# A change to a kernel

A Trainium2 kernel in Tile. Each change is traced through the code before it is run; then its result is given, and at the end why.

## The reference

~~~python
import numpy as np
import jax
import jax.numpy as jnp
def _softmax(x, axis=-1):
    return jax.nn.softmax(x, axis=axis)
def _gelu(x):
    return jax.nn.gelu(x, approximate=True)
def _silu(x):
    return jax.nn.silu(x)
def _sigmoid(x):
    return jax.nn.sigmoid(x)
def _layernorm(x, axis=-1, eps=1e-05):
    m = jnp.mean(x, axis=axis, keepdims=True)
    v = jnp.var(x, axis=axis, keepdims=True)
    return (x - m) / jnp.sqrt(v + eps)
def _scatter_add(tgt, idx, src, axis=0):
    return tgt.at[idx].add(src)
def _segment_sum(src, seg, n):
    return jax.ops.segment_sum(src, seg, n)
kernel_name = 'mk_adaln_ffn_d1_seqx_r2_a35757'
def setup_inputs(seed: int=0):
    np.random.seed(seed)
    _w = jnp.asarray
    def _rec_inputs():
        import jax
        import jax.numpy as jnp
        _rk = jax.random.key(seed)
        x = 0.5 + 0.2887 * jax.random.normal(jax.random.fold_in(_rk, 1), (8, 1024, 512), jnp.float32)
        _lenS = 1024 - jax.random.randint(jax.random.fold_in(_rk, 7), (8,), 0, max(1, 1024 // 4) + 1, jnp.int32)
        _lenS2 = 1024 - jax.random.randint(jax.random.fold_in(_rk, 8), (8,), 0, max(1, 1024 // 4) + 1, jnp.int32)
        condB_zX = jax.random.uniform(jax.random.fold_in(_rk, 11), (8,), jnp.float32, 0.0, 0.983423)
        condB_zY = jax.random.uniform(jax.random.fold_in(_rk, 12), (8,), jnp.float32, 0.0, 0.979075)
        condB_zR = jax.random.uniform(jax.random.fold_in(_rk, 13), (8,), jnp.float32, 0.0, 0.9968)
        return (x, condB_zX, condB_zY, condB_zR)
    x, condB_zX, condB_zY, condB_zR = _rec_inputs()
    def _L0_cond_setup():
        import jax, jax.numpy as jnp
        import numpy as np
        key = jax.random.key(seed)
        k1, k2, k3, k4 = jax.random.split(key, 4)
        B, H, W = (64, 512, 512)
        return {'y': jax.random.uniform(k1, (B, H, W), dtype=jnp.float32), 'zX': jax.random.uniform(k2, (B, 1), dtype=jnp.float32), 'zY': jax.random.uniform(k3, (B, 1), dtype=jnp.float32), 'zR': jax.random.uniform(k4, (B, 1), dtype=jnp.float32), 'dx': 1, 'dy': 1}
    _L0_cond_all = _L0_cond_setup()
    _L0_cond_in = {k: v for k, v in _L0_cond_all.items() if k in ()}
    del _L0_cond_all
    def _L0_ffn_setup():
        import jax, jax.numpy as jnp
        import numpy as np
        LORA_DIM = 16
        LORA_TOKEN_INDEX = 1
        B, S, D, H = (4, 1024, 512, 2048)
        key = jax.random.key(seed)
        ks = jax.random.split(key, 6)
        x = jax.random.normal(ks[0], (B, S, D), dtype=jnp.float32)
        W1 = jax.random.normal(ks[1], (H, D), dtype=jnp.float32) * 0.02
        b1 = jnp.zeros((H,), dtype=jnp.float32)
        W2 = jax.random.normal(ks[2], (D, H), dtype=jnp.float32) * 0.02
        b2 = jnp.zeros((D,), dtype=jnp.float32)
        scale = jnp.asarray(0.001, dtype=jnp.float32)
        return {'x': x, 'W1': W1, 'b1': b1, 'W2': W2, 'b2': b2, 'scale': scale}
    _L0_ffn_all = _L0_ffn_setup()
    _L0_ffn_in = {k: v for k, v in _L0_ffn_all.items() if k in ('W1', 'b1', 'W2', 'b2', 'scale')}
    del _L0_ffn_all
    return {'x': x, 'condB_zX': condB_zX, 'condB_zY': condB_zY, 'condB_zR': condB_zR, 'L0_ffn_W1': _L0_ffn_in['W1'], 'L0_ffn_b1': _L0_ffn_in['b1'], 'L0_ffn_W2': _L0_ffn_in['W2'], 'L0_ffn_b2': _L0_ffn_in['b2'], 'L0_ffn_scale': _L0_ffn_in['scale']}
def reference(x, condB_zX, condB_zY, condB_zR, L0_ffn_W1, L0_ffn_b1, L0_ffn_W2, L0_ffn_b2, L0_ffn_scale):
    import jax
    import jax.numpy as jnp
    def _L0_cond_ref(y, zX, zY, zR, dx, dy):
        import jax, jax.numpy as jnp
        import numpy as np
        yp_x = jnp.pad(y, ((0, 0), (0, 0), (1, 1)), mode='reflect')
        lap_x = (yp_x[:, :, :-2] - 2.0 * y + yp_x[:, :, 2:]) / (dx * dx)
        yp_y = jnp.pad(y, ((0, 0), (1, 1), (0, 0)), mode='reflect')
        lap_y = (yp_y[:, :-2, :] - 2.0 * y + yp_y[:, 2:, :]) / (dy * dy)
        du_dt = zX[:, :, None] * lap_x + zY[:, :, None] * lap_y + zR[:, :, None] * y * (1.0 - y)
        return du_dt
    def _L0_ffn_ref(x, W1, b1, W2, b2, scale):
        import jax, jax.numpy as jnp
        import numpy as np
        LORA_DIM = 16
        LORA_TOKEN_INDEX = 1
        B, S, D, H = (4, 1024, 512, 2048)
        Bx, Sx, Dx = x.shape
        Hx = W1.shape[0]
        lt = jax.lax.dynamic_slice_in_dim(x, LORA_TOKEN_INDEX, LORA_DIM, axis=1)
        even = lt[:, ::2, :]
        odd = lt[:, 1::2, :]
        m1 = (even[:, :4, :, None] * odd[:, :4, None, :]).reshape(Bx, Hx, Dx)
        m2 = (even[:, 4:, :, None] * odd[:, 4:, None, :]).reshape(Bx, Dx, Hx)
        h = jnp.einsum('bsd,hd->bsh', x, W1) + scale * jnp.einsum('bsd,bhd->bsh', x, m1) + b1
        h = jax.nn.gelu(h, approximate=False)
        out = jnp.einsum('bsh,oh->bso', h, W2) + scale * jnp.einsum('bsh,boh->bso', h, m2) + b2
        return out
    x = x + _L0_ffn_ref(_L0_cond_ref(x, condB_zX[:, None], condB_zY[:, None], condB_zR[:, None], 1, 1), L0_ffn_W1, L0_ffn_b1, L0_ffn_W2, L0_ffn_b2, L0_ffn_scale)
    return x
_drawn_inputs = setup_inputs
def setup_inputs(seed=0):
    import zlib
    import numpy as np
    out = dict(_drawn_inputs(seed))
    spreads = {'L0_ffn_b1': (0.0, 0.1), 'L0_ffn_b2': (0.0, 0.1)}
    factors = {'condB_zR': 3.461}
    for name, (base, spread) in spreads.items():
        noise = np.random.default_rng([zlib.crc32(name.encode()), seed]).standard_normal(out[name].shape)
        drawn = base * np.exp(spread * noise) if base else spread * noise
        out[name] = jnp.asarray(drawn.astype(out[name].dtype))
    for name, factor in factors.items():
        out[name] = (out[name] * factor).astype(out[name].dtype)
    return out
~~~

## The kernel

This version passes the check below.

~~~python
from contextlib import ExitStack
import concourse.bass as bass
import concourse.tile as tile
from concourse import mybir
from concourse._compat import with_exitstack
F32 = mybir.dt.float32
F32R = mybir.dt.float32r
AF = mybir.ActivationFunctionType
ALU = mybir.AluOpType
@with_exitstack
def kernel_body(
    ctx: ExitStack,
    tc: tile.TileContext,
    x: bass.AP,
    zx: bass.AP,
    zy: bass.AP,
    zr: bass.AP,
    w1: bass.AP,
    b1: bass.AP,
    w2: bass.AP,
    b2: bass.AP,
    scale: bass.AP,
    out: bass.AP,
):
    nc = tc.nc
    P = 128
    NB, S, D = x.shape
    H = w1.shape[0]
    NQ = H // D
    NT = 8 * NQ
    LA = 2
    const = ctx.enter_context(tc.tile_pool(name="const", bufs=1))
    xin = ctx.enter_context(tc.tile_pool(name="xin", bufs=1))
    tmp = ctx.enter_context(tc.tile_pool(name="tmp", bufs=6))
    stg = ctx.enter_context(tc.tile_pool(name="stg", bufs=5))
    ytp = ctx.enter_context(tc.tile_pool(name="ytp", bufs=2))
    ring = ctx.enter_context(tc.tile_pool(name="ring", bufs=4))
    gp = ctx.enter_context(tc.tile_pool(name="gp", bufs=3))
    ep = ctx.enter_context(tc.tile_pool(name="ep", bufs=2))
    accp = ctx.enter_context(tc.tile_pool(name="accp", bufs=2))
    ps_h = ctx.enter_context(tc.tile_pool(name="ps_h", bufs=4, space=bass.MemoryType.PSUM))
    ps_o = ctx.enter_context(tc.tile_pool(name="ps_o", bufs=1, space=bass.MemoryType.PSUM))
    w1b = const.tile([P, 4, NQ, 4, P], F32, name="w1b")
    w2b = const.tile([P, NQ, 4, D], F32, name="w2b")
    b2bc = const.tile([P, D], F32, name="b2bc")
    b1t = const.tile([P, 32], F32, name="b1t")
    zxs = const.tile([P, NB], F32, name="zxs")
    zys = const.tile([P, NB], F32, name="zys")
    zrs = const.tile([P, NB], F32, name="zrs")
    nzr = const.tile([P, NB], F32, name="nzr")
    k0s = const.tile([P, NB], F32, name="k0s")
    scl = const.tile([P, 1], F32, name="scl")
    xt = x.tensor
    ot = out.tensor
    def bcast(ap, n):
        return bass.AP(ap.tensor, 0, [[0, P], [1, n]])
    xtiles = {}
    def load_x(b, blk):
        X = xin.tile([P, 18, 130], F32, name="X")
        xtiles[b, blk] = X
        for g in range(4):
            c0 = 1 if g == 0 else 0
            c1 = 129 if g == 3 else 130
            col = 128 * g - 1 + c0
            lo, hi = 32 * g, 32 * g + 32
            row = S * b + 512 * blk - 1
            def src(r, npart, nrow, s0=0):
                off = (row + 16 * s0 + r) * D + col
                return bass.AP(xt, off, [[16 * D, npart], [D, nrow], [1, c1 - c0]])
            if b == 0 and blk == 0:
                nc.sync.dma_start(X[lo:hi, 1:18, c0:c1], src(1, 32, 17))
                nc.sync.dma_start(X[lo + 1 : hi, 0:1, c0:c1], src(0, 31, 1, 1))
            elif b == NB - 1 and blk == 1:
                nc.sync.dma_start(X[lo:hi, 0:17, c0:c1], src(0, 32, 17))
                nc.sync.dma_start(X[lo : hi - 1, 17:18, c0:c1], src(17, 31, 1))
            else:
                nc.sync.dma_start(X[lo:hi, :, c0:c1], src(0, 32, 18))
            if blk == 0:
                nc.gpsimd.tensor_copy(X[lo : lo + 1, 0, c0:c1], X[lo : lo + 1, 2, c0:c1])
            else:
                nc.sync.dma_start(
                    X[hi - 1 : hi, 17:18, c0:c1],
                    bass.AP(xt, (S * b + S - 2) * D + col, [[D, 1], [D, 1], [1, c1 - c0]]),
                )
        nc.gpsimd.tensor_copy(X[0:32, :, 0:1], X[0:32, :, 2:3])
        nc.gpsimd.tensor_copy(X[96:128, :, 129:130], X[96:128, :, 127:128])
    acc = {}
    def load_acc(b, blk):
        A = accp.tile([P, 4, D], F32, name="A")
        acc[b, blk] = A
        for jl in range(4):
            nc.sync.dma_start(
                A[32 * jl : 32 * jl + 32, :, :],
                bass.AP(xt, (S * b + 512 * blk + jl) * D, [[16 * D, 32], [4 * D, 4], [1, D]]),
            )
        for n in range(4):
            nc.gpsimd.tensor_tensor(A[:, n, :], A[:, n, :], b2bc, ALU.add)
    def store_acc(b, blk):
        A = acc.pop((b, blk))
        for jl in range(4):
            nc.sync.dma_start(
                bass.AP(ot, (S * b + 512 * blk + jl) * D, [[16 * D, 32], [4 * D, 4], [1, D]]),
                A[32 * jl : 32 * jl + 32, :, :],
            )
    def prep_w(q):
        A = accp.tile([P, 16, P], F32, name="A")
        B = accp.tile([P, 16, P], F32, name="A")
        for g in range(4):
            gs_ = slice(32 * g, 32 * g + 32)
            nc.sync.dma_start(
                A[gs_], bass.AP(w1.tensor, q * D * D + P * g, [[D, 32], [32 * D, 16], [1, P]])
            )
        for g in range(4):
            gs_ = slice(32 * g, 32 * g + 32)
            nc.sync.dma_start(
                B[gs_], bass.AP(w2.tensor, q * D + P * g, [[H, 32], [32 * H, 16], [1, P]])
            )
        for k in range(4):
            nc.vector.transpose(
                w1b[:, :, q, :, 32 * k : 32 * k + 32].rearrange("p d h c -> p h d c"),
                A[:, 4 * k : 4 * k + 4, :].rearrange("p h (d c) -> p h d c", d=4),
            )
        for k in range(4):
            nc.vector.transpose(
                w2b[:, q, :, P * k : P * k + P].rearrange("p f (k s) -> p k f s", k=4),
                B[:, 4 * k : 4 * k + 4, :].rearrange("p k (f c) -> p k f c", f=4),
            )
    stash = {}
    osc = {}
    stage = {}
    def chunk(b, blk, n):
        X = xtiles[b, blk]
        r = 4 * n + 1
        xc = X[:, r : r + 4, 1:129]
        ta = tmp.tile([P, 4, P], F32, name="t")
        tb = tmp.tile([P, 4, P], F32, name="t")
        tcc = tmp.tile([P, 4, P], F32, name="t")
        y = tmp.tile([P, 4, P], F32, name="t")
        nc.scalar.activation(
            tcc, xc, AF.Identity, bias=k0s[:, b : b + 1], scale=nzr[:, b : b + 1]
        )
        nc.vector.tensor_tensor(ta, X[:, r : r + 4, 0:128], X[:, r : r + 4, 2:130], ALU.add)
        nc.vector.tensor_tensor(
            tb, X[:, r - 1 : r + 3, 1:129], X[:, r + 1 : r + 5, 1:129], ALU.add
        )
        nc.vector.tensor_tensor(tcc, tcc, xc, ALU.mult)
        nc.vector.scalar_tensor_tensor(ta, ta, zxs[:, b : b + 1], tcc, ALU.mult, ALU.add)
        nc.vector.scalar_tensor_tensor(y, tb, zys[:, b : b + 1], ta, ALU.mult, ALU.add)
        st = stg.tile([P, 4, P], F32, name="st")
        stage[b, blk, n] = st
        nc.vector.transpose(
            st.rearrange("p f (j s) -> p j f s", j=4), y.rearrange("p j (f c) -> p j f c", f=4)
        )
        if blk == 0:
            if n == 0:
                stash[b] = ep.tile([P, 8, P], F32, name="stash")
                osc[b] = ep.tile([P, 4, 8], F32, name="osc")
            nc.scalar.activation(
                stash[b][:, 2 * n : 2 * n + 2, :], y[:, 1:4:2, :], AF.Copy, scale=scl[:, 0:1]
            )
            o = osc[b]
            if n == 0:
                nc.scalar.copy(o[:, :, 0:1], st[:, :, 64:65])
                nc.scalar.copy(o[:, :, 7:8], st[:, :, 1:2])
            else:
                nc.scalar.copy(o[:, :, 2 * n - 1 : 2 * n + 1], st[:, :, 0:65:64])
    yt = {}
    def split_y(b, blk, n):
        if n == 0:
            yt[b, blk] = (
                ytp.tile([P, 4, 512], F32R, name="yhi"),
                ytp.tile([P, 4, 512], F32R, name="ylo"),
            )
        yh, yl = yt[b, blk]
        st = stage.pop((b, blk, n))
        cs = slice(128 * n, 128 * n + 128)
        nc.scalar.copy(yh[:, :, cs], st)
        nc.vector.tensor_tensor(yl[:, :, cs], st, yh[:, :, cs].bitcast(F32), ALU.subtract)
    evs = {}
    def bcast_e(b, q):
        e1 = ep.tile([P, 4, P], F32, name="e1")
        e2 = ep.tile([P, 4, P], F32, name="e2")
        evs[b, q] = (e1, e2)
        sv = stash[b]
        for g in range(4):
            cs = slice(32 * g, 32 * g + 32)
            nc.gpsimd.partition_broadcast(
                e1[:, :, cs], sv[32 * g : 32 * g + 1, q, :].rearrange("p (f c) -> p f c", f=4)
            )
            nc.gpsimd.partition_broadcast(e2[:, :, cs], sv[32 * g : 32 * g + 1, 4:8, q::4])
    w1e = {}
    w2e = {}
    def split_w(name, eff):
        hi = ring.tile([P, 4, P], F32R, name=name + "h")
        lo = ring.tile([P, 4, P], F32R, name=name + "l")
        nc.scalar.copy(hi, eff)
        nc.vector.tensor_tensor(lo, eff, hi.bitcast(F32), ALU.subtract)
        return hi, lo
    def fold1(b, q, f):
        e1 = evs[b, q][0]
        o = osc[b]
        eff = tmp.tile([P, 4, P], F32, name="t")
        for fd in range(4):
            nc.vector.scalar_tensor_tensor(
                eff[:, fd, :], e1[:, f, :], o[:, fd, q : q + 1], w1b[:, fd, q, f, :],
                ALU.mult, ALU.add,
            )
        w1e[b, q, f] = split_w("w1", eff)
    def fold2(b, q, f):
        e2 = evs[b, q][1]
        o = osc[b]
        eff = tmp.tile([P, 4, P], F32, name="t")
        for t in range(4):
            nc.vector.scalar_tensor_tensor(
                eff[:, t, :], e2[:, t, :], o[:, f, 4 + t : 5 + t], w2b[:, q, f, P * t : P * t + P],
                ALU.mult, ALU.add,
            )
        w2e[b, q, f] = split_w("w2", eff)
    gs = {}
    def where(i):
        b, s = divmod(i, NT)
        return b, s // 8, (s // 4) % 2, s % 4
    def mm1(i):
        b, q, blk, f = where(i)
        wh, wl = w1e[b, q, f]
        yh, yl = yt[b, blk]
        h = ps_h.tile([P, 512], F32, name="h")
        for fd in range(4):
            for k, (w, y) in enumerate(((wh, yh), (wh, yl), (wl, yh))):
                nc.tensor.matmul(
                    h, w[:, fd, :], y[:, fd, :], start=fd == 0 and k == 0, stop=fd == 3 and k == 2
                )
        g = tmp.tile([P, 512], F32, name="t")
        gh = gp.tile([P, 512], F32R, name="gh")
        gl = gp.tile([P, 512], F32R, name="gl")
        nc.scalar.activation(g, h, AF.Gelu, bias=b1t[:, 4 * q + f : 4 * q + f + 1])
        nc.scalar.copy(gh, g)
        nc.vector.tensor_tensor(gl, g, gh.bitcast(F32), ALU.subtract)
        gs[i] = (gh, gl)
    pso = {}
    def mm2(i):
        b, q, blk, f = where(i)
        wh, wl = (w.rearrange("p t o -> p (t o)") for w in w2e[b, q, f])
        gh, gl = gs.pop(i)
        for n in range(4):
            if f == 0:
                pso[n] = ps_o.tile([P, D], F32, name=f"o{n}")
            cs = slice(128 * n, 128 * n + 128)
            for k, (g, w) in enumerate(((gh, wh), (gh, wl), (gl, wh))):
                nc.tensor.matmul(
                    pso[n], g[:, cs], w, start=f == 0 and k == 0, stop=f == 3 and k == 2
                )
        if f == 3:
            A = acc[b, blk]
            for n in range(4):
                nc.vector.tensor_tensor(A[:, n, :], pso[n], A[:, n, :], ALU.add)
            if q == NQ - 1:
                store_acc(b, blk)
    ev = {}
    def at(step, fn, *a):
        ev.setdefault(step, []).append((fn, a))
    first = -40
    for b in range(NB):
        B = NT * b
        if b == 0:
            for n in range(4):
                at(-26 + n, chunk, 0, 0, n)
            for n in range(4):
                at(-10, split_y, 0, 0, n)
            at(-12, bcast_e, 0, 0)
            for f in range(4):
                at(-8 + f, fold1, 0, 0, f)
                at(-8 + f, fold2, 0, 0, f)
        else:
            at(B - 28, load_x, b, 0)
            for n, s in enumerate((22, 21, 14, 13)):
                at(B - s, chunk, b, 0, n)
            for n in range(4):
                at(B - 5, split_y, b, 0, n)
        at(B - 12, load_x, b, 1)
        for n, s in enumerate((6, 5, 4, 3)):
            at(B - s, chunk, b, 1, n)
            at(B - (2, 2, 1, 0)[n], split_y, b, 1, n)
        for q in range(NQ):
            Q = B + 8 * q
            if Q == 0:
                continue
            at(Q - 6, bcast_e, b, q)
            for f in range(4):
                at(Q - 4 + f, fold1, b, q, f)
                at(Q - 2 + f, fold2, b, q, f)
        for blk in range(2):
            at(B + 4 * blk, load_acc, b, blk)
    for q in range(1, NQ):
        at(q - 4, prep_w, q)
    for dst, src in ((zxs, zx), (zys, zy), (zrs, zr)):
        nc.scalar.dma_start(dst, bcast(src, NB))
    nc.scalar.dma_start(scl, bcast(scale, 1))
    load_x(0, 0)
    nc.vector.tensor_scalar(nzr, zrs, -1.0, None, ALU.mult)
    nc.vector.scalar_tensor_tensor(k0s, zxs, -2.0, zrs, ALU.mult, ALU.add)
    nc.vector.scalar_tensor_tensor(k0s, zys, -2.0, k0s, ALU.mult, ALU.add)
    prep_w(0)
    b1r = const.tile([P, 32], F32, name="b1r")
    nc.gpsimd.memset(b1r, 0.0)
    for g in range(4):
        for q in range(NQ):
            lo = 32 * g + 4 * q
            nc.gpsimd.dma_start(
                b1r[lo : lo + 4, :],
                bass.AP(b1.tensor, D * q + P * g, [[32, 4], [1, 32]]),
            )
    nc.vector.transpose(b1t, b1r)
    nc.scalar.dma_start(b2bc, bcast(b2, D))
    N = NB * NT
    for i in range(first, N):
        if 0 <= i + LA < N:
            mm1(i + LA)
        if i >= 0:
            mm2(i)
        for fn, a in ev.get(i, ()):
            fn(*a)
_INS = [
    "x", "condB_zX", "condB_zY", "condB_zR",
    "L0_ffn_W1", "L0_ffn_b1", "L0_ffn_W2", "L0_ffn_b2", "L0_ffn_scale",
]
_OUTS = [((8, 1024, 512), "float32")]
def kernel(**inputs):
    import numpy as _np
    import concourse.bacc as _bacc
    import concourse.tile as _tile
    from concourse import mybir as _mybir
    from concourse.bass_utils import run_bass_kernel_spmd as _run
    nc = _bacc.Bacc("TRN2", target_bir_lowering=False, num_devices=1)
    arrays, args = {}, []
    for name in _INS:
        a = _np.ascontiguousarray(inputs[name])
        if a.ndim == 0:
            a = a.reshape(1)
        arrays[f"in_{name}_dram"] = a
        args.append(nc.dram_tensor(f"in_{name}_dram", a.shape, _mybir.dt.from_np(a.dtype), kind="ExternalInput").ap())
    for i, (shape, dtype) in enumerate(_OUTS):
        dt = _mybir.dt.from_np(_np.dtype(dtype))
        args.append(nc.dram_tensor(f"out_{i}_dram", shape, dt, kind="ExternalOutput").ap())
    with _tile.TileContext(nc) as tc:
        kernel_body(tc, *args)
    r = _run(nc, [arrays], core_ids=[0])
    got = tuple(r.results[0][f"out_{i}_dram"] for i in range(len(_OUTS)))
    return got[0]
~~~

## The check

Each version is built for the chip and then run in the instruction-level simulator with its race detector on. The run must end, and the outputs must be finite and agree with the reference within bounds. A version can fail by a data race, a semaphore race, a deadlock, NaN or inf, wrong values, a read of memory that it has not written, or a refusal by the build. The simulator fills memory that was never written with NaN and refuses most reads of bytes that still belong to an earlier tile. Tile gives a tile its slot at its first write; tiles of one tag take their slots in the order in which the code first writes them, while other ready work may be reordered; a deadlock over slots is found when the kernel is built. The race detector takes semaphore waits and drains, with what follows from them, as order. Queue order serves between TensorE's matmuls and transposes, except in the row-tile case below; on another engine it does not order a compute instruction's write after an earlier compute instruction's read, whatever the distance. It also counts as data races, when nothing orders them, two engines on one PSUM bank and 32-partition quadrant, reads included; two matmuls from different row tiles of one tiling mode into one bank and quadrant; and two Pool instructions in which different Q7 cores both read or both write the same 16 partitions, the cores being counted from each operand's start partition. A wait on an engine's compute instruction covers its earlier compute instructions. Most reads of SBUF or PSUM bytes last written under another tensor's name are refused, padding included.

## Change 1, to the kernel above

~~~diff
--- before.py
+++ after.py
@@ -3,6 +3,7 @@
 import concourse.tile as tile
 from concourse import mybir
 from concourse._compat import with_exitstack
+from concourse.masks import make_identity
 F32 = mybir.dt.float32
 F32R = mybir.dt.float32r
 AF = mybir.ActivationFunctionType
@@ -28,22 +29,39 @@
     H = w1.shape[0]
     NQ = H // D
     NT = 8 * NQ
-    LA = 2
+    LA = 3
+    ACTF = {1:1,2:1}
+    F1 = LA + 2
+    F2 = 3
+    FA = 2,3
+    FB = 2,3
+    X1 = (-1,0,1,2)
+    WE = 0
+    W1 = -1
+    W2 = 0
+    R23 = (0, 1)
+    CW = 4
+    EB = 7
+    CH0 = (18, 16, 14, 12)
+    CH1 = (9, 7, 5, 3)
+    SP0 = (5, 5, 5, 5)
+    SP1 = (2, 2, 1, 0)
     const = ctx.enter_context(tc.tile_pool(name="const", bufs=1))
     xin = ctx.enter_context(tc.tile_pool(name="xin", bufs=1))
-    tmp = ctx.enter_context(tc.tile_pool(name="tmp", bufs=6))
+    tmp = ctx.enter_context(tc.tile_pool(name="tmp", bufs=4))
     stg = ctx.enter_context(tc.tile_pool(name="stg", bufs=5))
     ytp = ctx.enter_context(tc.tile_pool(name="ytp", bufs=2))
     ring = ctx.enter_context(tc.tile_pool(name="ring", bufs=4))
-    gp = ctx.enter_context(tc.tile_pool(name="gp", bufs=3))
+    gp = ctx.enter_context(tc.tile_pool(name="gp", bufs=4))
     ep = ctx.enter_context(tc.tile_pool(name="ep", bufs=2))
     accp = ctx.enter_context(tc.tile_pool(name="accp", bufs=2))
     ps_h = ctx.enter_context(tc.tile_pool(name="ps_h", bufs=4, space=bass.MemoryType.PSUM))
     ps_o = ctx.enter_context(tc.tile_pool(name="ps_o", bufs=1, space=bass.MemoryType.PSUM))
-    w1b = const.tile([P, 4, NQ, 4, P], F32, name="w1b")
+    w1b = const.tile([P, NQ, 4, D], F32, name="w1b")
     w2b = const.tile([P, NQ, 4, D], F32, name="w2b")
+    ident = const.tile([P, P], F32, name="ident")
     b2bc = const.tile([P, D], F32, name="b2bc")
-    b1t = const.tile([P, 32], F32, name="b1t")
+    b1t = const.tile([P, NQ, 4], F32, name="b1t")
     zxs = const.tile([P, NB], F32, name="zxs")
     zys = const.tile([P, NB], F32, name="zys")
     zrs = const.tile([P, NB], F32, name="zrs")
@@ -55,35 +73,43 @@
     def bcast(ap, n):
         return bass.AP(ap.tensor, 0, [[0, P], [1, n]])
     xtiles = {}
-    def load_x(b, blk):
-        X = xin.tile([P, 18, 130], F32, name="X")
+    def load_x(b, blk, X=None, cuts=(0, 18), eng=nc.gpsimd):
+        if X is None:
+            X = xin.tile([P, 18, 130], F32, name="X")
         xtiles[b, blk] = X
-        for g in range(4):
-            c0 = 1 if g == 0 else 0
-            c1 = 129 if g == 3 else 130
-            col = 128 * g - 1 + c0
-            lo, hi = 32 * g, 32 * g + 32
-            row = S * b + 512 * blk - 1
-            def src(r, npart, nrow, s0=0):
-                off = (row + 16 * s0 + r) * D + col
-                return bass.AP(xt, off, [[16 * D, npart], [D, nrow], [1, c1 - c0]])
-            if b == 0 and blk == 0:
-                nc.sync.dma_start(X[lo:hi, 1:18, c0:c1], src(1, 32, 17))
-                nc.sync.dma_start(X[lo + 1 : hi, 0:1, c0:c1], src(0, 31, 1, 1))
-            elif b == NB - 1 and blk == 1:
-                nc.sync.dma_start(X[lo:hi, 0:17, c0:c1], src(0, 32, 17))
-                nc.sync.dma_start(X[lo : hi - 1, 17:18, c0:c1], src(17, 31, 1))
-            else:
-                nc.sync.dma_start(X[lo:hi, :, c0:c1], src(0, 32, 18))
-            if blk == 0:
-                nc.gpsimd.tensor_copy(X[lo : lo + 1, 0, c0:c1], X[lo : lo + 1, 2, c0:c1])
-            else:
-                nc.sync.dma_start(
-                    X[hi - 1 : hi, 17:18, c0:c1],
-                    bass.AP(xt, (S * b + S - 2) * D + col, [[D, 1], [D, 1], [1, c1 - c0]]),
-                )
-        nc.gpsimd.tensor_copy(X[0:32, :, 0:1], X[0:32, :, 2:3])
-        nc.gpsimd.tensor_copy(X[96:128, :, 129:130], X[96:128, :, 127:128])
+        row = S * b + 512 * blk - 1
+        cols = [(1, 130), (0, 130), (0, 130), (0, 129)]
+        def dma(g, s0, s1, r0, r1, at=None):
+            c0, c1 = cols[g]
+            if at is None:
+                at = row + 16 * s0 + r0
+            nc.sync.dma_start(
+                X[32 * g + s0 : 32 * g + s1, r0:r1, c0:c1],
+                bass.AP(
+                    xt, at * D + 128 * g - 1 + c0,
+                    [[16 * D, s1 - s0], [D, r1 - r0], [1, c1 - c0]],
+                ),
+            )
+        move = nc.scalar.copy if eng is nc.scalar else eng.tensor_copy
+        for r0, r1 in zip(cuts[:-1], cuts[1:]):
+            first = b == 0 and blk == 0 and r0 == 0
+            final = b == NB - 1 and blk == 1 and r1 == 18
+            for g in range(4):
+                dma(g, 0, 32, r0 + first, r1 - final)
+            rs = slice(max(r0, 1), min(r1, 17))
+            move(X[0:32, rs, 0:1], X[0:32, rs, 2:3])
+            move(X[96:128, rs, 129:130], X[96:128, rs, 127:128])
+            for g in range(4):
+                if first:
+                    dma(g, 1, 32, 0, 1)
+                if final:
+                    dma(g, 0, 31, 17, 18)
+                if blk == 0 and r0 == 0:
+                    lo = 32 * g
+                    c0, c1 = cols[g]
+                    move(X[lo : lo + 1, 0, c0:c1], X[lo : lo + 1, 2, c0:c1])
+                if blk == 1 and r1 == 18:
+                    dma(g, 31, 32, 17, 18, S * b + S - 2)
     acc = {}
     def load_acc(b, blk):
         A = accp.tile([P, 4, D], F32, name="A")
@@ -95,65 +121,88 @@
             )
         for n in range(4):
             nc.gpsimd.tensor_tensor(A[:, n, :], A[:, n, :], b2bc, ALU.add)
-    def store_acc(b, blk):
-        A = acc.pop((b, blk))
+    def store_acc(b, blk, n0=0, n1=4):
+        A = acc[b, blk]
         for jl in range(4):
             nc.sync.dma_start(
-                bass.AP(ot, (S * b + 512 * blk + jl) * D, [[16 * D, 32], [4 * D, 4], [1, D]]),
-                A[32 * jl : 32 * jl + 32, :, :],
-            )
-    def prep_w(q):
-        A = accp.tile([P, 16, P], F32, name="A")
-        B = accp.tile([P, 16, P], F32, name="A")
-        for g in range(4):
-            gs_ = slice(32 * g, 32 * g + 32)
-            nc.sync.dma_start(
-                A[gs_], bass.AP(w1.tensor, q * D * D + P * g, [[D, 32], [32 * D, 16], [1, P]])
-            )
-        for g in range(4):
-            gs_ = slice(32 * g, 32 * g + 32)
-            nc.sync.dma_start(
-                B[gs_], bass.AP(w2.tensor, q * D + P * g, [[H, 32], [32 * H, 16], [1, P]])
-            )
-        for k in range(4):
-            nc.vector.transpose(
-                w1b[:, :, q, :, 32 * k : 32 * k + 32].rearrange("p d h c -> p h d c"),
-                A[:, 4 * k : 4 * k + 4, :].rearrange("p h (d c) -> p h d c", d=4),
-            )
-        for k in range(4):
-            nc.vector.transpose(
-                w2b[:, q, :, P * k : P * k + P].rearrange("p f (k s) -> p k f s", k=4),
-                B[:, 4 * k : 4 * k + 4, :].rearrange("p k (f c) -> p k f c", f=4),
-            )
+                bass.AP(
+                    ot, (S * b + 512 * blk + 4 * n0 + jl) * D,
+                    [[16 * D, 32], [4 * D, n1 - n0], [1, D]],
+                ),
+                A[32 * jl : 32 * jl + 32, n0:n1, :],
+            )
+    w2n = {}
+    def load_w1(q):
+        nc.sync.dma_start(
+            w1b[:, q, :, :], bass.AP(w1.tensor, q * D * D, [[4 * D, P], [D, 4], [1, D]])
+        )
+    def load_w2(q):
+        w2n[q] = min(q + 1, NQ - 1)
+        nc.sync.dma_start(
+            w2b[:, w2n[q], :, :], bass.AP(w2.tensor, q * D, [[H, P], [P * H, 4], [1, D]])
+        )
+    def turn(pt, srcs):
+        for k, a in enumerate(srcs):
+            nc.tensor.transpose(pt[:, P * k : P * k + P], a, ident)
+    def bank(f, early):
+        if early:
+            return ps_o.tile([P, D], F32, name=f"o{f}")
+        return ps_h.tile([P, 512], F32, name="h")
+    turned = {}
+    def prep_w1(q, f, early=False):
+        turn_w1(q, f, early)
+        copy_w1(q, f)
+    def turn_w1(q, f, early=False):
+        pt = turned[q, f] = bank(f, early)
+        turn(pt, [w1b[:, q, f, k::4] for k in range(4)])
+    def copy_w1(q, f):
+        nc.scalar.copy(w1b[:, q, f, :], turned.pop((q, f)))
+    def prep_w2(q, fs, early=False):
+        pts = [bank(f, early) for f in fs]
+        for f, pt in zip(fs, pts):
+            turn(pt, [w2b[:, w2n[q], k, f::4] for k in range(4)])
+        for f, pt in zip(fs, pts):
+            nc.scalar.copy(w2b[:, q, f, :], pt)
     stash = {}
     osc = {}
     stage = {}
+    parts = {}
     def chunk(b, blk, n):
+        react(b, blk, n)
+        stencil(b, blk, n)
+        keep(b, blk, n)
+    def react(b, blk, n):
+        st = stg.tile([P, 4, P], F32, name="st")
+        stage[b, blk, n] = st
+        r = 4 * n + 1
+        nc.scalar.activation(
+            st, xtiles[b, blk][:, r : r + 4, 1:129], AF.Identity,
+            bias=k0s[:, b : b + 1], scale=nzr[:, b : b + 1],
+        )
+    def stencil(b, blk, n, mid=None):
         X = xtiles[b, blk]
         r = 4 * n + 1
-        xc = X[:, r : r + 4, 1:129]
         ta = tmp.tile([P, 4, P], F32, name="t")
-        tb = tmp.tile([P, 4, P], F32, name="t")
-        tcc = tmp.tile([P, 4, P], F32, name="t")
         y = tmp.tile([P, 4, P], F32, name="t")
-        nc.scalar.activation(
-            tcc, xc, AF.Identity, bias=k0s[:, b : b + 1], scale=nzr[:, b : b + 1]
-        )
         nc.vector.tensor_tensor(ta, X[:, r : r + 4, 0:128], X[:, r : r + 4, 2:130], ALU.add)
         nc.vector.tensor_tensor(
-            tb, X[:, r - 1 : r + 3, 1:129], X[:, r + 1 : r + 5, 1:129], ALU.add
+            y, X[:, r - 1 : r + 3, 1:129], X[:, r + 1 : r + 5, 1:129], ALU.add
         )
-        nc.vector.tensor_tensor(tcc, tcc, xc, ALU.mult)
-        nc.vector.scalar_tensor_tensor(ta, ta, zxs[:, b : b + 1], tcc, ALU.mult, ALU.add)
-        nc.vector.scalar_tensor_tensor(y, tb, zys[:, b : b + 1], ta, ALU.mult, ALU.add)
-        st = stg.tile([P, 4, P], F32, name="st")
-        stage[b, blk, n] = st
+        if mid:
+            mid()
+        st = stage[b, blk, n]
+        nc.vector.tensor_tensor(st, st, X[:, r : r + 4, 1:129], ALU.mult)
+        nc.vector.scalar_tensor_tensor(ta, ta, zxs[:, b : b + 1], st, ALU.mult, ALU.add)
+        nc.vector.scalar_tensor_tensor(y, y, zys[:, b : b + 1], ta, ALU.mult, ALU.add)
+        parts[b, blk, n] = y, st
         nc.vector.transpose(
-            st.rearrange("p f (j s) -> p j f s", j=4), y.rearrange("p j (f c) -> p j f c", f=4)
+            st.rearrange("p f (j s) -> p j f s", j=4), y.rearrange("p j (c f) -> p j f c", f=4)
         )
+    def keep(b, blk, n):
+        y, st = parts.pop((b, blk, n))
         if blk == 0:
-            if n == 0:
-                stash[b] = ep.tile([P, 8, P], F32, name="stash")
+            if b not in stash:
+                stash[b] = const.tile([P, 8, P], F32, name="stash")
                 osc[b] = ep.tile([P, 4, 8], F32, name="osc")
             nc.scalar.activation(
                 stash[b][:, 2 * n : 2 * n + 2, :], y[:, 1:4:2, :], AF.Copy, scale=scl[:, 0:1]
@@ -166,7 +215,7 @@
                 nc.scalar.copy(o[:, :, 2 * n - 1 : 2 * n + 1], st[:, :, 0:65:64])
     yt = {}
     def split_y(b, blk, n):
-        if n == 0:
+        if (b, blk) not in yt:
             yt[b, blk] = (
                 ytp.tile([P, 4, 512], F32R, name="yhi"),
                 ytp.tile([P, 4, 512], F32R, name="ylo"),
@@ -176,73 +225,96 @@
         cs = slice(128 * n, 128 * n + 128)
         nc.scalar.copy(yh[:, :, cs], st)
         nc.vector.tensor_tensor(yl[:, :, cs], st, yh[:, :, cs].bitcast(F32), ALU.subtract)
-    evs = {}
-    def bcast_e(b, q):
-        e1 = ep.tile([P, 4, P], F32, name="e1")
-        e2 = ep.tile([P, 4, P], F32, name="e2")
-        evs[b, q] = (e1, e2)
-        sv = stash[b]
+    e1s = {}
+    e2s = {}
+    def bcast_e1(b, q):
+        assert b + 1 not in stash
+        e1 = e1s[b, q] = ep.tile([P, 4, P], F32, name="e1")
         for g in range(4):
             cs = slice(32 * g, 32 * g + 32)
             nc.gpsimd.partition_broadcast(
-                e1[:, :, cs], sv[32 * g : 32 * g + 1, q, :].rearrange("p (f c) -> p f c", f=4)
-            )
-            nc.gpsimd.partition_broadcast(e2[:, :, cs], sv[32 * g : 32 * g + 1, 4:8, q::4])
+                e1[:, :, cs],
+                stash[b][32 * g : 32 * g + 1, q, :].rearrange("p (c f) -> p f c", f=4),
+            )
+    def bcast_e2(b, q):
+        assert b + 1 not in stash
+        e2 = e2s[b, q] = ep.tile([P, 4, P], F32, name="e2")
+        for g in range(4):
+            cs = slice(32 * g, 32 * g + 32)
+            nc.gpsimd.partition_broadcast(
+                e2[:, :, cs], stash[b][32 * g : 32 * g + 1, 4:8, q::4]
+            )
     w1e = {}
     w2e = {}
-    def split_w(name, eff):
+    def fold(name, e, o, base, on_act):
         hi = ring.tile([P, 4, P], F32R, name=name + "h")
         lo = ring.tile([P, 4, P], F32R, name=name + "l")
+        eff = tmp.tile([P, 4, P], F32, name="t")
+        base = base.rearrange("p (k h) -> p k h", k=4)
+        for k in range(4):
+            if on_act:
+                nc.scalar.activation(eff[:, k, :], e[k], AF.Copy, scale=o[k])
+            else:
+                nc.vector.scalar_tensor_tensor(
+                    eff[:, k, :], e[k], o[k], base[:, k, :], ALU.mult, ALU.add
+                )
+        if on_act:
+            nc.vector.tensor_tensor(eff, eff, base, ALU.add)
         nc.scalar.copy(hi, eff)
         nc.vector.tensor_tensor(lo, eff, hi.bitcast(F32), ALU.subtract)
         return hi, lo
-    def fold1(b, q, f):
-        e1 = evs[b, q][0]
-        o = osc[b]
-        eff = tmp.tile([P, 4, P], F32, name="t")
-        for fd in range(4):
-            nc.vector.scalar_tensor_tensor(
-                eff[:, fd, :], e1[:, f, :], o[:, fd, q : q + 1], w1b[:, fd, q, f, :],
-                ALU.mult, ALU.add,
-            )
-        w1e[b, q, f] = split_w("w1", eff)
-    def fold2(b, q, f):
-        e2 = evs[b, q][1]
-        o = osc[b]
-        eff = tmp.tile([P, 4, P], F32, name="t")
-        for t in range(4):
-            nc.vector.scalar_tensor_tensor(
-                eff[:, t, :], e2[:, t, :], o[:, f, 4 + t : 5 + t], w2b[:, q, f, P * t : P * t + P],
-                ALU.mult, ALU.add,
-            )
-        w2e[b, q, f] = split_w("w2", eff)
+    def fold1(b, q, f, on_act=False):
+        e = e1s[b, q][:, f, :]
+        o = [osc[b][:, k, q : q + 1] for k in range(4)]
+        w1e[b, q, f] = fold("w1", [e] * 4, o, w1b[:, q, f, :], on_act)
+    def fold2(b, q, f, on_act=False):
+        e = [e2s[b, q][:, k, :] for k in range(4)]
+        o = [osc[b][:, f, 4 + k : 5 + k] for k in range(4)]
+        w2e[b, q, f] = fold("w2", e, o, w2b[:, q, f, :], on_act)
+    plain = [(q, blk) for q in range(NQ) for blk in range(2)]
+    opening = [(0, 0), (1, 0), (1, 1), (0, 1)] + plain[4:]
+    steps = []
+    for b in range(NB):
+        groups = opening if b == 0 else plain
+        for k, (q, blk) in enumerate(groups):
+            steps += [(b, q, blk, f, k) for f in range(4)]
+    N = len(steps)
     gs = {}
-    def where(i):
-        b, s = divmod(i, NT)
-        return b, s // 8, (s // 4) % 2, s % 4
-    def mm1(i):
-        b, q, blk, f = where(i)
+    hs = {}
+    def mm1(i, c0=0, c1=512):
+        b, q, blk, f = steps[i][:4]
         wh, wl = w1e[b, q, f]
         yh, yl = yt[b, blk]
-        h = ps_h.tile([P, 512], F32, name="h")
+        if c0 == 0:
+            hs[i] = ps_h.tile([P, 512], F32, name="h")
+            gs[i] = (
+                gp.tile([P, 512], F32R, name="gh"),
+                gp.tile([P, 512], F32R, name="gl"),
+            )
+        h = hs[i]
+        gh, gl = gs[i]
+        cs = slice(c0, c1)
         for fd in range(4):
             for k, (w, y) in enumerate(((wh, yh), (wh, yl), (wl, yh))):
                 nc.tensor.matmul(
-                    h, w[:, fd, :], y[:, fd, :], start=fd == 0 and k == 0, stop=fd == 3 and k == 2
+                    h[:, cs], w[:, fd, :], y[:, fd, cs],
+                    start=fd == 0 and k == 0, stop=fd == 3 and k == 2,
                 )
-        g = tmp.tile([P, 512], F32, name="t")
-        gh = gp.tile([P, 512], F32R, name="gh")
-        gl = gp.tile([P, 512], F32R, name="gl")
-        nc.scalar.activation(g, h, AF.Gelu, bias=b1t[:, 4 * q + f : 4 * q + f + 1])
-        nc.scalar.copy(gh, g)
-        nc.vector.tensor_tensor(gl, g, gh.bitcast(F32), ALU.subtract)
-        gs[i] = (gh, gl)
+    def act1(i, c0=0, c1=512):
+        b, q, blk, f = steps[i][:4]
+        h = hs[i]
+        gh, gl = gs[i]
+        cs = slice(c0, c1)
+        g = tmp.tile([P, 512], F32, name="t")[:, cs]
+        nc.scalar.activation(g, h[:, cs], AF.Gelu, bias=b1t[:, q, f : f + 1])
+        nc.scalar.copy(gh[:, cs], g)
+        nc.vector.tensor_tensor(gl[:, cs], g, gh[:, cs].bitcast(F32), ALU.subtract)
     pso = {}
-    def mm2(i):
-        b, q, blk, f = where(i)
+    def mm2(i, ns=range(4)):
+        b, q, blk, f, pos = steps[i]
         wh, wl = (w.rearrange("p t o -> p (t o)") for w in w2e[b, q, f])
-        gh, gl = gs.pop(i)
-        for n in range(4):
+        gh, gl = gs[i]
+        for n in ns:
             if f == 0:
                 pso[n] = ps_o.tile([P, D], F32, name=f"o{n}")
             cs = slice(128 * n, 128 * n + 128)
@@ -252,74 +324,136 @@
                 )
         if f == 3:
             A = acc[b, blk]
-            for n in range(4):
+            for n in ns:
                 nc.vector.tensor_tensor(A[:, n, :], pso[n], A[:, n, :], ALU.add)
-            if q == NQ - 1:
+            if pos >= 2 * NQ - 2 and len(ns) == 4:
                 store_acc(b, blk)
     ev = {}
     def at(step, fn, *a):
         ev.setdefault(step, []).append((fn, a))
-    first = -40
+    for f in range(4):
+        if f >= WE:
+            at(W1 + f, prep_w1, 1, f)
+        at(W2 + f, prep_w2, 1, (f,))
+    for n in range(4):
+        at(X1[n], chunk, 0, 1, n)
+        at(X1[n], split_y, 0, 1, n)
+    at(6, load_acc, 0, 1)
+    at(8, load_w1, 2)
+    at(8, load_w2, 2)
+    at(9, load_w1, 3)
+    at(14, load_w2, 3)
+    for f in range(4):
+        at(10 + f, prep_w1, 2, f)
+        at(10 + f, prep_w2, 2, (f,))
+        at(16 + f, prep_w1, 3, f)
+    at(18, prep_w2, 3, range(4))
     for b in range(NB):
         B = NT * b
-        if b == 0:
-            for n in range(4):
-                at(-26 + n, chunk, 0, 0, n)
-            for n in range(4):
-                at(-10, split_y, 0, 0, n)
-            at(-12, bcast_e, 0, 0)
-            for f in range(4):
-                at(-8 + f, fold1, 0, 0, f)
-                at(-8 + f, fold2, 0, 0, f)
-        else:
+        if b > 0:
             at(B - 28, load_x, b, 0)
-            for n, s in enumerate((22, 21, 14, 13)):
+            for n, s in enumerate(CH0):
                 at(B - s, chunk, b, 0, n)
-            for n in range(4):
-                at(B - 5, split_y, b, 0, n)
-        at(B - 12, load_x, b, 1)
-        for n, s in enumerate((6, 5, 4, 3)):
-            at(B - s, chunk, b, 1, n)
-            at(B - (2, 2, 1, 0)[n], split_y, b, 1, n)
-        for q in range(NQ):
-            Q = B + 8 * q
+            for n, s in enumerate(SP0):
+                at(B - s, split_y, b, 0, n)
+            at(B - 12, load_x, b, 1)
+            for n, s in enumerate(CH1):
+                at(B - s, chunk, b, 1, n)
+            for n, s in enumerate(SP1):
+                at(B - s, split_y, b, 1, n)
+            for blk in range(2):
+                at(B + 4 * blk, load_acc, b, blk)
+        groups = opening if b == 0 else plain
+        starts = [
+            (B + 4 * k, q) for k, (q, blk) in enumerate(groups)
+            if k == 0 or groups[k - 1][0] != q
+        ]
+        for n, (Q, q) in enumerate(starts):
             if Q == 0:
                 continue
-            at(Q - 6, bcast_e, b, q)
+            if n > 1:
+                at(starts[n - 2][0] + 1, bcast_e1, b, q)
+                at(starts[n - 2][0] + 1, bcast_e2, b, q)
+            elif b > 0:
+                at(B - EB, bcast_e1, b, q)
+                at(B - EB, bcast_e2, b, q)
             for f in range(4):
-                at(Q - 4 + f, fold1, b, q, f)
-                at(Q - 2 + f, fold2, b, q, f)
-        for blk in range(2):
-            at(B + 4 * blk, load_acc, b, blk)
-    for q in range(1, NQ):
-        at(q - 4, prep_w, q)
-    for dst, src in ((zxs, zx), (zys, zy), (zrs, zr)):
-        nc.scalar.dma_start(dst, bcast(src, NB))
-    nc.scalar.dma_start(scl, bcast(scale, 1))
-    load_x(0, 0)
+                at(Q - F1 + f, fold1, b, q, f, ACTF[1])
+                at(Q - F2 + f, fold2, b, q, f, ACTF[2])
+    warm = const.tile([P, 1], F32, name="warm")
+    nc.vector.memset(warm, 0.0)
+    nc.scalar.activation(warm, warm, AF.Gelu)
+    nc.scalar.dma_start(zys, bcast(zy, NB))
+    nc.gpsimd.dma_start(zrs, bcast(zr, NB))
+    nc.gpsimd.dma_start(zxs, bcast(zx, NB))
+    load_x(0, 0, cuts=(0, 10, 18), eng=nc.vector)
+    nc.gpsimd.dma_start(scl, bcast(scale, 1))
+    make_identity(nc, ident)
+    load_w1(0)
+    nc.gpsimd.dma_start(b1t, bass.AP(b1.tensor, 0, [[4, P], [D, NQ], [1, 4]]))
+    nc.gpsimd.dma_start(b2bc, bcast(b2, D))
+    load_w2(0)
+    room = w1b[:, 2:4, :, :].rearrange("p q f d -> p (q f d)")[:, 0 : 18 * 130]
+    load_x(0, 1, X=room.rearrange("p (r c) -> p r c", c=130))
+    load_w1(1)
+    load_w2(1)
+    load_acc(0, 0)
     nc.vector.tensor_scalar(nzr, zrs, -1.0, None, ALU.mult)
     nc.vector.scalar_tensor_tensor(k0s, zxs, -2.0, zrs, ALU.mult, ALU.add)
     nc.vector.scalar_tensor_tensor(k0s, zys, -2.0, k0s, ALU.mult, ALU.add)
-    prep_w(0)
-    b1r = const.tile([P, 32], F32, name="b1r")
-    nc.gpsimd.memset(b1r, 0.0)
-    for g in range(4):
-        for q in range(NQ):
-            lo = 32 * g + 4 * q
-            nc.gpsimd.dma_start(
-                b1r[lo : lo + 4, :],
-                bass.AP(b1.tensor, D * q + P * g, [[32, 4], [1, 32]]),
-            )
-    nc.vector.transpose(b1t, b1r)
-    nc.scalar.dma_start(b2bc, bcast(b2, D))
-    N = NB * NT
-    for i in range(first, N):
-        if 0 <= i + LA < N:
-            mm1(i + LA)
-        if i >= 0:
+    for n in (1, 0):
+        react(0, 0, n)
+        stencil(0, 0, n)
+    keep(0, 0, 0)
+    bcast_e1(0, 0)
+    split_y(0, 0, 1)
+    split_y(0, 0, 0)
+    for f in range(4):
+        prep_w1(0, f, early=True)
+        fold1(0, 0, f, f in FA)
+        mm1(f, 0, 256)
+        if f == R23[0]:
+            react(0, 0, 2)
+        if f == R23[1]:
+            react(0, 0, 3)
+    keep(0, 0, 1)
+    for n in (2, 3):
+        stencil(0, 0, n)
+        keep(0, 0, n)
+    for f in range(4):
+        act1(f, 0, 256)
+    split_y(0, 0, 2)
+    split_y(0, 0, 3)
+    bcast_e2(0, 0)
+    prep_w2(0, range(4), early=True)
+    for f in range(4):
+        if f < WE:
+            turn_w1(1, f, early=True)
+    for f in range(4):
+        mm1(f, 256, 512)
+        fold2(0, 0, f, f in FB)
+        act1(f, 256, 512)
+        if f >= CW and f - CW < WE:
+            copy_w1(1, f - CW)
+    for f in range(max(0, min(4 - CW, WE)), WE):
+        copy_w1(1, f)
+    bcast_e1(0, 1)
+    bcast_e2(0, 1)
+    done = 4
+    for i in range(-1, N):
+        while done <= min(i + LA, N - 1):
+            mm1(done)
+            act1(done)
+            done += 1
+        if 0 <= i < N - 2:
             mm2(i)
         for fn, a in ev.get(i, ()):
             fn(*a)
+    for n in range(4):
+        for i in (N - 2, N - 1):
+            mm2(i, (n,))
+        if n % 2:
+            store_acc(NB - 1, 1, n - 1, n + 1)
 _INS = [
     "x", "condB_zX", "condB_zY", "condB_zR",
     "L0_ffn_W1", "L0_ffn_b1", "L0_ffn_W2", "L0_ffn_b2", "L0_ffn_scale",
~~~

### Trace

1. Hunks in order.
- `LA` 3 and schedule constants; `tmp` 6→4, `gp` 3→4; `w1b` reshaped; new `ident`, `b1t [P,4,4]`.
- `load_x`: row cuts, optional `X`, halo columns for rows 1..16 only.
- `store_acc` takes a range. `prep_w` becomes plain loads plus TensorE transposes through `o0..o3` or `h`.
- `chunk` split in three; feature order `(c f)`; `stash` moves to `const` (one slot).
- `bcast_e1/e2`, `fold` with a ScalarE path, `mm1`/`act1` by column range, `mm2` by `ns`.
- New event table, opening and tail.

2. Space. Added: `gp` 4 KiB, `ident` 0.5 KiB. Removed: `tmp` 4 KiB, `stash` 4 KiB, `b1r`. SBUF use shrinks by about 3.5 KiB. PSUM stays at 4 `h` banks plus `o0..o3`.

3. `load_x`. For (0,0): rows 1..9, then 10..17, then `dma(g, 1, 32, 0, 1)`; row 0 of partition `32g` is copied from row 2. For (7,1): partition 31, row 16 is token 511+496+16 = 1023, inside `x`; row 17 there is token 1022, the reflection. Group 3 ends at column 383+128 = 511. Are unwritten halo corners read? The horizontal sum reads rows `r..r+3` in 1..16; rows 0 and 17 are read only at `1:129`. The Pool copies on `X[96:128]` and `X[96:97]` both start at partition 96, so core 0 serves 96..111 in both.

4. Feature layout. With `(c f)`, `st[32g+c, f]` holds d = 128g+4c+f = 4p+f. `load_w1` puts W1 row 512q+4p+f at `w1b[p,q,f]`. Transposing `k::4` gives `pt[p', 128k+p] = W1[512q+4p+f, 4p'+k]`, which matches `y[:, fd=k]`. `b1t[p,q,f] = b1[512q+4p+f]` matches. `e1[:, f, 32g+c] = stash[32g, q, 4c+f]` is even-token feature 4p+f, and `osc[:, k, q]` is odd-token feature 4p'+k, so the product is m1.

5. W2. The load gives `W2[128k+p, 512q+d]`; `f::4` transposed gives `W2[128k+p, 512q+4p'+f]`. In m2, o = 128t + i//4 and h = 512(i%4)+j. `stash[32g, 4+t, q::4]` is i = 128g+4c+q, so o = 128t+32g+c; `osc[:, f, 4+k]` is j = 4p'+f. These agree. The stencil is still `(k0 - zr*x)*x + zx*ta + zy*y`.

6. Slot rotation in `w2b`. Raw q0 goes to slot 1, q1 to slot 2. `prep_w2(0)` reads all of slot 1 before `prep_w2(1,(f,))` at steps 0..3 overwrites it. Raw q2 goes to slot 3 at step 8 and is turned into slot 2 at 10..13. Raw q3 goes to slot 3 at 14. Would the in-place turn at 18 read converted data? All 16 transposes are written before the four copies. It needs four `h` tiles at once; `act1(21)` is emitted before step 18's events, so all four free. `prep_w1` in place reads only `w1b[:, q, f]` before its copy.

7. `room` is 2340 floats of `w1b[:, 2:4]`, written and read under the name `w1b`. Its readers sit at steps -1..2; `load_w1(2)` and `load_w1(3)` come at 8 and 9, a tracked write-after-read on one tile.

8. Operands. The transposes take fp32 SBUF input and `ident`, and write fp32 to PSUM; the Trainium skill, "PSUM — Partial Sum Buffer", says several transposes packed in one bank are fine because nothing accumulates. The body of `make_identity` is left out. The ScalarE `Copy` in `fold` takes `o[k]`, a `[P,1]` fp32 SBUF scale. No Pool instruction touches PSUM.

9. Opening. `fold1(0,0)` needs `stash` row 0 and `osc[:,:,0]`, both from `keep(0,0,0)`. `mm1(f,0,256)` reads columns of n = 0,1, both split. The four `h` tiles stay live until `act1(f,256,512)`; do the transposes need one meanwhile? `early=True` sends them to `ps_o`. The second half's `start` clears the bank's bits, but the first group is complete and its data was already read; Tile serializes the ScalarE read and the TensorE write on the same bank. `bcast_e2(0,0)` and `fold2(0,0)` follow `keep(0,0,2)` and `keep(0,0,3)`. In `tmp`, `y` of n=1 holds one slot to `keep(0,0,1)`, leaving three for `eff`.

10. `gp` and `ring`. At step i, `act1(i+3)` precedes `mm2(i)`: four tiles live, four slots. `fold1` at Q-5+f reuses the slot last read by `mm1(Q-4+f)`, emitted at Q-7+f, and feeds `mm1(Q+f)` at Q-3+f. `fold2` at Q-3+f follows `mm2(Q-4+f)`. For b=0 the starts are 0, 4, 12, 16, 24. `fold1(0,1,f)` at f-1 is registered after `prep_w1(1,f)`; `fold1(0,2,f)` at 11+f follows the prep at 10+f; q3 folds at 19+f and 21+f follow preps at 16+f and 18.

11. `ep` and `stash`. For b=0 the broadcasts come at steps 1, 5, 13; each takes the slot of a tile whose last fold is at the opening, 4, 12. At B-7 both slots are needed; the last `fold2` of q3 is at B-8. At B+1 and B+9 the predecessors end at B and B+8. `stash[b+1]` appears at B+14, after the latest broadcasts (13 for b=0, B+9 otherwise), so the assert holds.

12. `stg`, five slots, b>0. `st` tiles come at B-18, -16, -14, -12, -9, and a sixth at B-7, while `split_y(b,0,·)` is written at B-5. Is that a cycle? The sixth waits for `split_y(b,0,0)`. That needs the `yhi`/`ylo` slot of (b-1,0), whose last reader `mm1(B-5)` is emitted at B-8, ahead of the blocked `react`. `split_y` writes no `st` or `t` tile, so tag order does not place it behind the `react`, and ready work may be reordered. Meanwhile `ta` and `y` hold two of four `t` slots. No cycle closes. After B-5 at most four `st` tiles are live.

13. Accumulators and tail. `load_acc(0,1)` at 6 precedes its first use in `mm2(11)`. `load_acc(b,0)` at B takes the slot stored at B-5. `pos >= 6` selects the two q3 groups. The loop ends at `mm2(253)`; the tail adds f=2,3 per n, `stop` at f=3, and stores n 0..1 and 2..3 at token offset `4*n0+jl`.

14. Weighing. Layouts, first writes and slot counts all close. The riskiest place is the sixth `st` tile at B-7, which rests on the scheduler moving `split_y(b,0,0)` forward; `mm1(B-5)` being emitted at B-8 makes that possible. Were it not moved, the build would report a deadlock. The forecast is a pass.

Verdict before the run: it passes the check (chance of passing: 77 in 100).

### Result

The version passed the check.

## Why change 1 passed

A near version gave wrong values:

~~~text
output 0 (8, 1024, 512): relative error 1.193e-01 (under 2e-2 is asked for); farthest at (2, 6, 374): 0.018898427486419678 for 0.5635190010070801
~~~

From that version to this one:

~~~diff
--- before.py
+++ after.py
@@ -343,5 +343,5 @@
     at(8, load_w2, 2)
     at(9, load_w1, 3)
-    at(13, load_w2, 3)
+    at(14, load_w2, 3)
     for f in range(4):
         at(10 + f, prep_w1, 2, f)
~~~

The change stages raw W2 blocks inside `w2b` itself, and slot 3 is used twice: `w2n[q] = min(q + 1, NQ - 1)` gives 3 for both q=2 and q=3. Raw q2 lands there at step 8 and is read by `prep_w2(2,(f,))` at `10 + f`, the last at step 13. `at(14, load_w2, 3)` puts the next load after that read, and Tile orders the write after it.

In the near version, `at(13, load_w2, 3)` is registered before `at(10 + f, prep_w2, 2, (f,))`, and a step's events run in registration order. The load is then written before the f=3 transposes, so Tile makes them read raw q3. `w2b[:, 2, 3, :]` receives the q3 rows: 128 of the 2048 hidden units, h = 1024+4p+3, use wrong W2 values in every batch. All accesses are ordered and the bytes are written under `w2b`, so nothing races and the values stay finite. That fits the relative error of 1.193e-01; the message names no instruction, but this line is the only difference.

The deciding rule comes from the code: emission order defines which load a read sees. A chip would likely compute the same wrong product (not run).

The trace in hindsight. The forecast was right. Step 6 decided it: it set the reads of raw q2 at 10..13 and the reload of slot 3 at 14, though it did not note that the margin is a single step, and step 14 ranked the `st` slots as riskier. Step 3 misstates one order: for (0,0), `dma(g, 1, 32, 0, 1)` is written inside the first cut, before the loads of rows 10..17, not after them; the rows are disjoint, so nothing depends on it. Step 8 rested on the left-out body of `make_identity`. Step 12 rested on the scheduler moving `split_y(b,0,0)` ahead of the blocked `react`; the completed build settles that no slot deadlock arises there. The pass also settles that the tiles of step 2 fit and, for the checker, the Pool copies of step 3.

To carry over. When a change stages successive loads in one slice of a tile through a step table, compare each reload's step with the last reader's step, and on a tie read the registration order, since a load emitted first is ordered cleanly and delivers the wrong block.
